# A change to a kernel

A Trainium2 kernel in raw Bass. Each change is traced through the code before it is run; then its result is given, and at the end why.

## The inputs

From the reference program:

~~~python
kernel_name = 'mk_cond_seq_d4_seqx_r8_7ae296'
~~~

The reference program's inputs, by name, type and shape:

~~~text
x: float32 [32, 128, 144]
cond_1152: float32 [32, 144]
L0_cond_g1: float32 [1]
L0_cond_g2: float32 [1]
L0_cond_qkv_w: float32 [432, 144]
L0_cond_qkv_b: float32 [432]
L0_cond_qg: float32 [1]
L0_cond_kg: float32 [1]
L0_cond_proj_w: float32 [144, 144]
L0_cond_proj_b: float32 [144]
L0_cond_fc1_w: float32 [576, 144]
L0_cond_fc1_b: float32 [576]
L0_cond_fc2_w: float32 [144, 576]
L0_cond_fc2_b: float32 [144]
L0_cond_ada_w: float32 [864, 144]
L0_cond_ada_b: float32 [864]
L1_cond_w_qkv: float32 [144, 432]
L1_cond_b_qkv: float32 [432]
L1_cond_w_proj: float32 [144, 144]
L1_cond_b_proj: float32 [144]
L1_cond_w_fc1: float32 [144, 576]
L1_cond_b_fc1: float32 [576]
L1_cond_w_fc2: float32 [576, 144]
L1_cond_b_fc2: float32 [144]
L1_cond_w_ada: float32 [144, 864]
L1_cond_b_ada: float32 [864]
L2_cond_qkv_w: float32 [144, 432]
L2_cond_qkv_b: float32 [432]
L2_cond_out_w: float32 [144, 144]
L2_cond_out_b: float32 [144]
L2_cond_w1: float32 [144, 576]
L2_cond_b1: float32 [576]
L2_cond_w2: float32 [576, 144]
L2_cond_b2: float32 [144]
L2_cond_ada_w: float32 [144, 864]
L2_cond_ada_b: float32 [864]
L3_cond_qkv_w: float32 [144, 432]
L3_cond_qkv_b: float32 [432]
L3_cond_proj_w: float32 [144, 144]
L3_cond_proj_b: float32 [144]
L3_cond_fc1_w: float32 [144, 576]
L3_cond_fc1_b: float32 [576]
L3_cond_fc2_w: float32 [576, 144]
L3_cond_fc2_b: float32 [144]
L3_cond_ada_w: float32 [144, 864]
L3_cond_ada_b: float32 [864]
~~~

## The kernel

This version passes the check below. Parts that the changes do not touch are left out, as marked.

~~~python
from contextlib import ExitStack
import concourse.bass as bass
from concourse import mybir
F32 = mybir.dt.float32
BF16 = mybir.dt.bfloat16
ALU = mybir.AluOpType
ACT = mybir.ActivationFunctionType
AX_X = mybir.AxisListType.X
LAYERS = 4
KINDS = "aaat"
SEQS, TOK, DIM = 32, 128, 144
HEADS = 16
# ... lines 13 to 18 stand in the diff
QKM = 96
QKT = 2 * DIM // QKM
FCT = 5
FCM = [128, 128, 128, 128, 64]
# ... lines 23 to 25 left out
SCORE_ROWS = 120
MAX_ROW = 126
CH = 4
# ... lines 29 to 32 left out
PBUFS = 4
LIN_USES = {
# ... lines 35 to 46 left out
LIN_BANK = {name: use[0] for name, use in LIN_USES.items()}
OF_NEXT = {"T1_0", "T1_1", "QK0", "QK1", "QK2", "Q0", "Q1", "Q2", "Q3", "V0", "V1", "mT0", "mT1"}
def uses_of(this, nxt):
    flips = ["T1_0", "T1_1"] if nxt else []
    qk = ["QK0", "QK1", "QK2"] if nxt == "a" else []
    tok = ["Q0", "Q1", "Q2", "Q3"] if nxt == "t" else []
# ... lines 53 to 62 left out
def use_before(use, this, nxt):
    order = uses_of(this, nxt)
    bank = LIN_BANK[use]
    same = [name for name in order[:order.index(use)] if LIN_BANK[name] == bank]
    if same:
        return same[-1], 0
# ... lines 69 to 78 stand in the diff
    "v_done": 2, "v_ready": 2,
    "score_done": STEPS, "max_done": STEPS, "max_high": GB, "max_low": GB,
# ... lines 81 to 111 left out
def blocks_kernel(nc, t, out):
    ctx = ExitStack()
    with ctx:
        def sb(name, shape, dt=F32):
            return ctx.enter_context(nc.sbuf_tensor(name, shape, dt))
# ... lines 117 to 133 stand in the diff
        stats = [sb(f"stats{i}", [128, GB, 6]) for i in range(2)]
        moments = [sb(f"moments{i}", [128, GB, 2]) for i in range(2)]
        mean_sq = sb("mean_sq", [128, 2, GB])
# ... lines 137 to 146 stand in the diff
        qk_rest = sb("qk_rest", [QKM, QKT, GT])
        q_room = sb("q_room", [128, HEADS * GT // 2])
        k_room = sb("k_room", [128, HEADS * GT // 2])
# ... lines 150 to 156 left out
        p_room = sb("p_room", [128, PBUFS * CH * TOK])
# ... lines 158 to 170 left out
        raw_room = sb("raw_room", [128, 2 * QKT * GT])
        raw2 = raw_room[0:QKM, :].rearrange("p (i t n) -> p i t n", i=2, t=QKT)
# ... lines 173 to 178 stand in the diff
        tok_qkv = v_room[:, 0:GB * 3 * DIM].rearrange("p (b n) -> p b n", b=GB)
        tok_prod = q_room[:, 0:MIX]
        tok_weighted = [k_room[:, 0:MIX], raw_room[:, 0:MIX]]
# ... lines 182 to 188 left out
        cT = sb("cT", [128, SEQS])
        cT_rem = sb("cT_rem", [REM + 1, SEQS])
        c_exp = sb("c_exp", [128, 2, SEQS])
# ... lines 192 to 214 stand in the diff
            if name in TOKEN_ONLY:
                group = group.plus(-FIRST_TOKEN_GROUP)
            n = PER_GROUP[name] if name in PER_GROUP else PER_GROUP_DMA[name]
            value = group.times(unit * n, unit * (n * (1 - ago) + k + 1))
            if group.reg is None and value <= 0:
                return
            eng.wait_ge(S[name], value)
        def start_with(eng, names):
            for name in names:
                eng.sem_inc(S[name], PER_GROUP[name] if name in PER_GROUP else 16 * PER_GROUP_DMA[name])
# ... lines 225 to 229 left out
        def h_read_by(i, kinds):
            if i == 1:
                return "fc1_done", FCT - 1
            return ("v_done", 1) if kinds[0] == "a" else ("tok_done", GB - 1)
        @block.sync
        def _(eng):
# ... lines 236 to 257 stand in the diff
                    eng.dma_start(gates[:, w, :, :].rearrange("p b n -> p (b n)"), src.partition_broadcast(128))\
                       .then_inc(S["gates_loaded"], 16)
            def load_stack(J):
# ... lines 261 to 269 left out
                rows = parts_dram.rearrange("i (s d h) n -> s i d (h n)", s=2, d=HD)
                at = 0
                for i, n in enumerate((3, 2, 1)):
                    src = rows[0, i].rearrange("(o d) n -> o d n", o=1).broadcast_to([n, HD, HEADS * GT])
                    eng.dma_start(q_stack[at * HD:(at + n) * HD, :, :].rearrange("p h n -> p (h n)"), src)\
                       .then_inc(S["stack_loaded"], 16)
                    src = rows[1, 0:3 - i].rearrange("i d n -> i d n")
# ... lines 277 to 281 left out
                eng.sem_inc(setup["carrier"], 1)
# ... lines 283 to 302 left out
            def body(G, l, nxt):
# ... lines 304 to 314 left out
                eng.sem_inc(setup["carrier"], 1)
# ... lines 316 to 322 left out
            eng.wait_ge(setup["out"], 16 * GROUPS)
        @block.gpsimd
        def _(eng):
            start_with(eng, ("qk_low", "tok_weighted", "n1_rstd", "n2_rstd", "mods1", "mods2"))
            eng.memset(ident[:, :], 0.0).then_inc(setup["const"], 1)
            eng.memset(pick[:, :, :], 0.0).then_inc(setup["const"], 1)
            eng.memset(spread[:, :], 0.0).then_inc(setup["const"], 1)
            eng.memset(neg_half[:, :], -0.5).then_inc(setup["const"], 1)
            eng.wait_ge(setup["const"], 4)
            eng.affine_select(out=ident[:, :], in_=ident[:, :], compare_op=ALU.not_equal, fill=1.0,
                              base=0, pattern=[[-1, 128]], channel_multiplier=1).then_inc(setup["const"], 1)
            heads = pick[:, :, :].rearrange("p t (s h) -> p t s h", s=2)
            for a in range(QKM // HEADS):
                eng.affine_select(out=heads, in_=heads, compare_op=ALU.not_equal, fill=1.0, base=-a * HEADS,
                                  pattern=[[0, QKT], [0, 2], [-1, HEADS]], channel_multiplier=1)\
                   .then_inc(setup["const"], 1)
                eng.wait_ge(setup["const"], 6 + a)
            eng.affine_select(out=heads[:, :, 0, :], in_=heads[:, :, 0, :], compare_op=ALU.is_ge, fill=0.0,
                              base=DIM - 1, pattern=[[-QKM, QKT], [0, HEADS]], channel_multiplier=-1)\
               .then_inc(setup["const"], 1)
            eng.affine_select(out=heads[:, :, 1, :], in_=heads[:, :, 1, :], compare_op=ALU.is_ge, fill=0.0,
                              base=-DIM, pattern=[[QKM, QKT], [0, HEADS]], channel_multiplier=1)\
               .then_inc(setup["const"], 1)
            rows = spread[:, :].rearrange("m (s d h) -> m s d h", s=2, d=HD)
# ... lines 347 to 349 left out
            eng.tensor_copy(ident_b[:, :], ident[:, :]).then_inc(setup["const"], 1)
# ... lines 351 to 359 left out
            def rstd_of(J, i):
                need(eng, ("n1_var", "n2_var")[i], J, 2)
                need(eng, ("n1_ready", "n2_ready")[i], J, GB - 1, ago=1)
                eng.tensor_tensor(rstd[i][:, :], var[i][:, :], neg_half[:, :], ALU.pow)\
                   .then_inc(S[("n1_rstd", "n2_rstd")[i]], 1)
# ... lines 365 to 371 left out
            def weight(J, b):
# ... lines 373 to 377 left out
                shape = [128, HEADS, HD, HEADS]
                e = tok_e[:, b % 2, :].rearrange("p (h o k) -> p h o k", h=HEADS, o=1).broadcast_to(shape)
# ... lines 380 to 391 stand in the diff
                    weight(G, 0)
# ... lines 393 to 405 left out
        def _(eng):
            start_with(eng, ("h1_ready_act", "h2_ready_act", "qk_high", "v_ready", "mT_copied", "exp_done",
                             "o_copied", "oT_ready", "gelu_ready", "tok_ready", "tok_exp", "qk_sq", "norm_ln", "norm_exp"))
            for h in range(4):
# ... lines 410 to 461 stand in the diff
                eng.activation(qk_sq[:, T, :], qk_raw[:, T, :], ACT.Square).then_inc(S["qk_sq"], 1)
            def head_norms(J):
                need(eng, "norm_max", J, 0)
                eng.activation(norm_t[:, 0, :], norm2[:, :], ACT.Ln).then_inc(S["norm_ln"], 1)
# ... lines 466 to 468 left out
            def high(J, l, T):
                if T == 0:
                    need(eng, "parts_stored", J, 2, ago=1)
                if l == 0:
                    need(eng, "qk_scaled", J, T)
                    src = qk_fit[:, T, :]
                else:
                    need(eng, "qk_done", J, T)
                    src = lin[LIN_BANK[f"QK{T}"]][0:QKM, :]
# ... lines 478 to 492 left out
            def copy_o(G, b):
# ... lines 494 to 498 left out
                eng.activation(o_feat[:, b % 2, :], o_bank[b % 2][:, :], ACT.Copy).then_inc(S["o_copied"], 1)
            def copy_oT(G, b):
# ... lines 501 to 503 left out
                bank = lin[LIN_BANK[f"OD{b}"]]
                eng.activation(oT_rem[0:REM, b * TOK:(b + 1) * TOK], bank[0:REM, TOK:2 * TOK], ACT.Copy)
                eng.activation(oT[:, b * TOK:(b + 1) * TOK], bank[:, 0:TOK], ACT.Copy).then_inc(S["oT_ready"], 1)
            def token_qkv(J, b):
                need(eng, "tok_done", J, b)
                need(eng, "tok_weighted", J, b, ago=1)
                eng.activation(tok_qkv[:, b, :], lin[LIN_BANK[f"Q{b}"]][:, 0:3 * DIM], ACT.Copy)\
                   .then_inc(S["tok_ready"], 1)
            def token_exp(J, b):
# ... lines 513 to 519 stand in the diff
            for T in range(QKT):
# ... lines 521 to 588 left out
                    token_exp(G.plus(1), 1)
# ... lines 590 to 606 stand in the diff
            eng.memset(silu_rem[:, :], 1.0).then_inc(setup["silu"], 1)
            eng.wait_ge(setup["silu"], 3)
            eng.reciprocal(c_exp[:, 0, :], c_exp[:, 1, :]).then_inc(setup["silu"], 1)
            eng.reciprocal(c_exp_rem[:, 0, :], c_exp_rem[:, 1, :]).then_inc(setup["silu"], 1)
            eng.wait_ge(setup["silu"], 5)
            eng.tensor_tensor(silu[:, :], cT[:, :], c_exp[:, 0, :], ALU.mult).then_inc(setup["silu"], 1)
            eng.tensor_tensor(silu_rem[0:REM, :], cT_rem[0:REM, :], c_exp_rem[:, 0, :], ALU.mult)\
               .then_inc(setup["silu"], 1)
            eng.wait_ge(setup["gain"], 64)
            eng.wait_ge(setup["const"], CONSTS)
# ... lines 617 to 626 stand in the diff
                    if l:
                        ins = eng.tensor_scalar(d[:, :, 1, :], v[:, :, 1, :], 1.0, None, ALU.add)
                    else:
# ... lines 630 to 636 stand in the diff
                pre = ("n1", "n2")[i]
# ... lines 638 to 643 left out
                for b in range(GB):
                    eng.bn_stats(stats[i][:, b, :], x[:, bass.ds(J.in_layer(GB) + b, 1), :].rearrange("p o d -> p (o d)"))\
                       .then_inc(S[pre + "_stats"], 1)
                need(eng, pre + "_stats", J, GB - 1)
                stand_alone(eng)
                for b in range(GB):
                    eng.bn_aggr(moments[i][:, b, :], stats[i][:, b, :]).then_inc(S[pre + "_aggr"], 1)
                need(eng, pre + "_aggr", J, GB - 1)
                if l == 0:
# ... lines 653 to 655 left out
                    eng.tensor_tensor(mean_sq[:, 1, :], mean_sq[:, 0, :], moments[i][:, :, 1], ALU.add)\
                       .then_inc(S[pre + "_var"], 1)
                    need(eng, pre + "_var", J, 1)
                    eng.tensor_scalar(var[i][:, :], mean_sq[:, 1, :], float(DIM), 1e-24, ALU.mult, ALU.max)\
                       .then_inc(S[pre + "_var"], 1)
                else:
                    eng.tensor_scalar(var[i][:, :], moments[i][:, :, 1], 1e-6, None, ALU.add)\
                       .then_inc(S[pre + "_var"], 3)
            def normalise(J, l, i):
                pre = ("n1", "n2")[i]
                need(eng, pre + "_rstd", J, 0)
                need(eng, ("t1_done", "t2_done")[i], J, 1, ago=1)
                for b in range(GB):
                    src = x[:, bass.ds(J.in_layer(GB) + b, 1), :].rearrange("p o d -> p (o d)")
                    if l == 0:
                        ins = eng.tensor_scalar(normed[i][:, b, :], src, rstd[i][:, b:b + 1], None, ALU.mult)
                    else:
# ... lines 673 to 692 stand in the diff
                    need(eng, "qk_scaled", J, QKT - 1, ago=1)
                    need(eng, "qk_sq", J, QKT - 1, ago=1)
                eng.tensor_copy(qk_raw[:, T, :], lin[LIN_BANK[f"QK{T}"]][0:QKM, :]).then_inc(S["qk_taken"], 1)
# ... lines 696 to 905 left out
        def _(eng):
# ... lines 907 to 909 left out
            def bank_of(use, J, this, nxt):
                before, turns = use_before(use, this, nxt)
                if before is not None:
                    _, name, k = LIN_USES[before]
                    need(eng, name, J, k, ago=(use in OF_NEXT) - (before in OF_NEXT) + turns)
# ... lines 915 to 951 stand in the diff
                for T in range(QKT):
                    need(eng, "qk_sq", J, T)
                    ins = eng.matmul(st_bank[0][0:2 * HEADS, :], pick[:, T, :], qk_sq[:, T, :], start=T == 0,
                                     stop=T == QKT - 1)
                ins.then_inc(S["norm_done"], 1)
# ... lines 957 to 963 left out
            def values(J, l, h, **turn):
                bank = bank_of(f"V{h}", J, **turn)
# ... lines 966 to 973 stand in the diff
                if i == 0:
# ... lines 975 to 979 left out
                tok = slice(b * TOK, (b + 1) * TOK)
                for j in range(CH):
                    h = CH * c + j
                    ins = eng.matmul(score_bank[i % 2][:, j * TOK:(j + 1) * TOK], q_stack[0:SCORE_ROWS, h, tok],
                                     k_stack[0:SCORE_ROWS, h, tok], start=True, stop=True)
                ins.then_inc(S["score_done"], 1)
# ... lines 986 to 1019 left out
            def o_to_tokens(G, b):
                need(eng, "o_copied", G, b)
                for c in range(CHUNKS):
                    ins = eng.transpose(o_bank[b % 2][:, c * TOK:(c + 1) * TOK],
                                        o_feat[:, b % 2, c * TOK:(c + 1) * TOK], ident[:, :])
                ins.then_inc(S["o_tok_done"], 1)
            def flip_o(G, b, **turn):
                if turn["this"] == "a":
                    need(eng, "o_normed", G, b)
                    src = o_tok[:, b % 2, :]
                else:
                    need(eng, f"mixed{b}", G, 0)
                    src = mixed[:, b, :]
                bank = bank_of(f"OD{b}", G, **turn)
# ... lines 1034 to 1036 left out
            def token_qkv(J, l, b, **turn):
                if b == 0:
                    need(eng, "h1_ready_act", J, 3)
# ... lines 1040 to 1050 stand in the diff
                for b in range(2):
                    tok = slice((2 * h + b) * TOK, (2 * h + b + 1) * TOK)
                    o = bank[:, b * DIM:(b + 1) * DIM]
                    eng.matmul(o, oT[:, tok], w_o[l][:, :], start=True, stop=False)
# ... lines 1055 to 1068 stand in the diff
                    if b == 0:
                        need(eng, "gelu_ready", G, T)
                    k = 128 if T < FCT - 1 else FCM[T] + 1
# ... lines 1072 to 1083 stand in the diff
            flip_rows(first, 0, 1, **start)
            for T in range(QKT):
# ... lines 1086 to 1094 left out
            def body(G, l, nxt):
# ... lines 1096 to 1149 left out
                for h in range(2):
                    bank = bank_of(f"M{h}", G, **turn)
                    for b in (2 * h, 2 * h + 1):
                        if nxt_kind == "a":
                            scores(J, CHUNKS + 2 * b)
                        ins = down(G, l, bank, b)
# ... lines 1156 to 1158 left out
                                flip_max(J, 0, **turn)
# ... lines 1160 to 1165 stand in the diff
    import concourse.bacc as bacc
    from concourse.bass_utils import run_bass_kernel_spmd
    names = {
        0: ("qkv_w", "qkv_b", "proj_w", "proj_b", "fc1_w", "fc1_b", "fc2_w", "fc2_b", "ada_w", "ada_b"),
        1: ("w_qkv", "b_qkv", "w_proj", "b_proj", "w_fc1", "b_fc1", "w_fc2", "b_fc2", "w_ada", "b_ada"),
        2: ("qkv_w", "qkv_b", "out_w", "out_b", "w1", "b1", "w2", "b2", "ada_w", "ada_b"),
        3: ("qkv_w", "qkv_b", "proj_w", "proj_b", "fc1_w", "fc1_b", "fc2_w", "fc2_b", "ada_w", "ada_b"),
# ... lines 1173 to 1192 stand in the diff
        a = np.ascontiguousarray(a)
# ... lines 1194 to 1199 left out
~~~

## The check

Each version is built for the chip and then run in the instruction-level simulator with its race detector on. The run must end, and the outputs must be finite and agree with the reference within bounds. A version can fail by a data race, a semaphore race, a deadlock, NaN or inf, wrong values, a read of memory that it has not written, or a refusal by the build. The simulator fills memory that was never written with NaN and refuses most reads of bytes that still belong to an earlier tile. The race detector takes semaphore waits and drains, with what follows from them, as order. Queue order serves between TensorE's matmuls and transposes, except in the row-tile case below; on another engine it does not order a compute instruction's write after an earlier compute instruction's read, whatever the distance. It also counts as data races, when nothing orders them, two engines on one PSUM bank and 32-partition quadrant, reads included; two matmuls from different row tiles of one tiling mode into one bank and quadrant; and two Pool instructions in which different Q7 cores both read or both write the same 16 partitions, the cores being counted from each operand's start partition. A wait on an engine's compute instruction covers its earlier compute instructions. Most reads of SBUF or PSUM bytes last written under another tensor's name are refused, padding included.

## Change 1, to the kernel above

~~~diff
--- before.py
+++ after.py
@@ -13,6 +13,9 @@
 HD = DIM // HEADS
 HIDDEN = 4 * DIM
 REM = DIM - 128
+COPIES = 7
+REM_ROWS = COPIES * REM
+MID_ROW, LOW_ROW, BIAS_ROW = 64, 96, 48
 GB = 4
 GT = GB * TOK
 GROUPS = SEQS // GB
@@ -69,10 +72,14 @@
     if this is None:
         return None, 0
     return [name for name in uses_of("a", this) if LIN_BANK[name] == bank][-1], 1
+W_QK, W_V, W_F1 = 0, 2 * DIM, 3 * DIM
+W_COLS = 3 * DIM + HIDDEN
+ONES = 5 + 1
 CONSTS = 4 + 1 + QKM // HEADS + 2 + 1 + 1
 PER_GROUP = {
-    "n1_stats": GB, "n1_aggr": GB, "n1_var": 3, "n1_rstd": 1, "n1_ready": GB,
-    "n2_stats": GB, "n2_aggr": GB, "n2_var": 3, "n2_rstd": 1, "n2_ready": GB,
+    "n1_stats": GB, "n1_aggr": GB, "n1_var": 3, "n1_rstd": 1, "n1_ready": GB + 1,
+    "n2_stats": GB, "n2_aggr": GB, "n2_var": 3, "n2_rstd": 1, "n2_ready": GB + 1,
+    "h1_parts": 4, "h2_parts": 4,
     "t1_done": 2, "t2_done": 2,
     "h1_ready_act": 4, "h1_ready_dve": 4, "h2_ready_act": 4, "h2_ready_dve": 4,
     "qk_done": QKT, "qk_taken": QKT, "qk_high": QKT, "qk_mid": QKT, "qk_low": QKT,
@@ -117,17 +124,13 @@
         def ps(name):
             return ctx.enter_context(nc.psum_tensor(name, [128, 512], F32))
         x = sb("x", [128, SEQS, DIM])
-        w_qk = [sb(f"w_qk{l}", [128, 2 * DIM]) for l in range(LAYERS)]
-        w_qk_rem = [sb(f"w_qk_rem{l}", [REM + 1, 2 * DIM]) for l in range(LAYERS)]
-        w_v = [sb(f"w_v{l}", [128, DIM]) for l in range(LAYERS)]
-        w_v_rem = [sb(f"w_v_rem{l}", [REM + 1, DIM]) for l in range(LAYERS)]
+        w_h = [sb(f"w_h{l}", [128, W_COLS]) for l in range(LAYERS)]
+        w_h_rem = [sb(f"w_h_rem{l}", [128, W_COLS], BF16) for l in range(LAYERS)]
         w_o = [sb(f"w_o{l}", [128, DIM]) for l in range(LAYERS)]
         w_o_rem = [sb(f"w_o_rem{l}", [REM + 1, DIM]) for l in range(LAYERS)]
-        w_f1 = [sb(f"w_f1{l}", [128, HIDDEN]) for l in range(LAYERS)]
-        w_f1_rem = [sb(f"w_f1_rem{l}", [REM + 1, HIDDEN]) for l in range(LAYERS)]
         w_f2 = [sb(f"w_f2{l}", [128, FCT, DIM]) for l in range(LAYERS)]
         mod_main = sb("mod_main", [128, LAYERS, 4, SEQS])
-        mod_rem = sb("mod_rem", [REM, LAYERS, 4, SEQS])
+        mod_rem = sb("mod_rem", [REM_ROWS, LAYERS, 4, SEQS])
         ident = sb("ident", [128, 128])
         ident_b = sb("ident_b", [128, 128], BF16)
         neg_half = sb("neg_half", [128, GB])
@@ -137,10 +140,13 @@
         var = [sb(f"var{i}", [128, GB]) for i in range(2)]
         rstd = [sb(f"rstd{i}", [128, GB]) for i in range(2)]
         normed = [sb(f"normed{i}", [128, GB, DIM]) for i in range(2)]
+        normed_last = [sb(f"normed_last{i}", [128, GB, REM_ROWS]) for i in range(2)]
         mods = [sb(f"mods{i}", [128, 2, GB]) for i in range(2)]
-        mods_rem = [sb(f"mods_rem{i}", [REM, 2, GB]) for i in range(2)]
+        mods_rem = [sb(f"mods_rem{i}", [REM_ROWS, 2, GB]) for i in range(2)]
         hT = [sb(f"hT{i}", [128, GT]) for i in range(2)]
-        hT_rem = [sb(f"hT_rem{i}", [REM + 1, GT]) for i in range(2)]
+        hT_last = [sb(f"hT_last{i}", [REM_ROWS, GT]) for i in range(2)]
+        hT_rem = [sb(f"hT_rem{i}", [128, GT], BF16) for i in range(2)]
+        h_rest = sb("h_rest", [128, GT])
         part_high = sb("part_high", [QKM, QKT, GT], BF16)
         part_mid = sb("part_mid", [QKM, QKT, GT], BF16)
         part_low = sb("part_low", [QKM, QKT, GT], BF16)
@@ -173,6 +179,7 @@
         qk_raw, qk_sq = raw2[:, 0], raw2[:, 1]
         qk_fit = sb("qk_fit", [QKM, QKT, GT])
         norm2 = sb("norm2", [2 * HEADS, GT])
+        mod_last = norm2[0:REM, :].rearrange("p (l i b) -> p l i b", l=LAYERS, i=4)
         norm_y = sb("norm_y_buf", [2 * HEADS, 2, GT])
         norm_t = sb("norm_t_buf", [2 * HEADS, 2, GT])
         MIX = HEADS * HEADS * HD
@@ -192,23 +199,30 @@
         c_exp_rem = sb("c_exp_rem", [REM, 2, SEQS])
         silu = sb("silu", [128, SEQS])
         silu_rem = sb("silu_rem", [REM + 1, SEQS])
+        w_ada = [q_room[:, l * 6 * DIM:(l + 1) * 6 * DIM] for l in range(LAYERS)]
         flat = gelu[:, :, :].rearrange("p t n -> p (t n)")
-        w_ada = flat[:, 0:6 * DIM]
-        w_ada_rem = flat[0:REM + 1, 2 * GT:2 * GT + 6 * DIM]
+        gate_rows = flat[0:SEQS, 0:LAYERS * 2 * DIM].rearrange("b (l n) -> b l n", l=LAYERS)
+        w_ada_rem = [raw_room[0:REM + 1, l * 6 * DIM:(l + 1) * 6 * DIM] for l in range(LAYERS - 1)]
+        w_ada_rem.append(flat[0:REM + 1, LAYERS * 2 * DIM:(LAYERS * 2 + 6) * DIM])
+        w_stage = [k_room[:, l * W_COLS:(l + 1) * W_COLS] for l in range(LAYERS)]
+        w_rest = p_room[:, 0:W_COLS]
+        w_parts = p_room[:, W_COLS:2 * W_COLS].bitcast(BF16).rearrange("p (i n) -> p i n", i=2)
+        copier = sb("copier", [REM, REM_ROWS])
+        part_of = sb("part_of", [128, 3])
         gain = sb("gain", [128, 2])
-        gate_rows = sb("gate_rows", [SEQS, 2, DIM])
         score_bank = [ps(f"score_bank{i}") for i in range(2)]
         st_bank = [ps(f"st_bank{i}") for i in range(2)]
         o_bank = [ps(f"o_bank{i}") for i in range(2)]
         lin = [ps(f"lin{i}") for i in range(2)]
+        mod_banks = (lin, score_bank, st_bank, o_bank)
         lin_b = [lin[i][:, :].bitcast(BF16) for i in range(2)]
         parts_dram = nc.dram_tensor("parts_dram", [3, 2 * DIM, GT], BF16, kind="Internal").ap()
         gates_dram = nc.dram_tensor("gates_dram", [LAYERS, 2, SEQS, DIM], F32, kind="Internal").ap()
         mix_dram = nc.dram_tensor("mix_dram", [GB, HEADS, TOK, HD], F32, kind="Internal").ap()
         S = {name: ctx.enter_context(nc.semaphore(name)) for name in [*PER_GROUP, *PER_GROUP_DMA]}
         setup = {name: ctx.enter_context(nc.semaphore("set_" + name)) for name in (
-            "x", "weights", "c", "ada", "gain", "const", "ones", "c_exp", "silu", "mods_done", "mods_kept",
-            "gates_kept", "gates_stored", "picks", "carrier", "out")}
+            "x", "weights_first", "weights", "stage_clear", "staged", "split", "c", "ada0", "ada1", "ada2", "ada3", "gain", "const", "ones",
+            "clear", "c_exp", "silu", "mods_done", "mods_kept", "gates_kept", "gates_stored", "picks", "carrier", "out")}
         block = ctx.enter_context(nc.Block())
         def need(eng, name, group, k, ago=0):
             unit = 1 if name in PER_GROUP else 16
@@ -236,22 +250,18 @@
             start_with(eng, PER_GROUP_DMA)
             eng.dma_start(cT[:, :], t["cT"][0:128, :]).then_inc(setup["c"], 16)
             eng.dma_start(cT_rem[0:REM, :], t["cT"][128:DIM, :]).then_inc(setup["c"], 16)
+            for l in range(LAYERS):
+                eng.dma_start(w_ada[l], t[f"ada{l}"][0:128, :]).then_inc(setup[f"ada{l}"], 16)
+                eng.dma_start(w_ada_rem[l], t[f"ada{l}"][128:DIM + 1, :]).then_inc(setup[f"ada{l}"], 16)
             for i, name in enumerate(("g1", "g2")):
                 eng.dma_start(gain[:, i:i + 1], t[name].partition_broadcast(128)).then_inc(setup["gain"], 16)
             for i, name in enumerate(("qg", "kg")):
                 eng.dma_start(head_gain[i * HEADS:(i + 1) * HEADS, :], t[name].partition_broadcast(HEADS))\
                    .then_inc(setup["gain"], 16)
-            for l in range(LAYERS):
-                if l:
-                    eng.wait_ge(setup["mods_done"], l)
-                eng.dma_start(w_ada[:, :], t[f"ada_w{l}"][0:128, :]).then_inc(setup["ada"], 16)
-                eng.dma_start(w_ada_rem[0:REM, :], t[f"ada_w{l}"][128:DIM, :]).then_inc(setup["ada"], 16)
-                eng.dma_start(w_ada_rem[REM:REM + 1, :], t[f"ada_b{l}"].rearrange("(o n) -> o n", o=1))\
-                   .then_inc(setup["ada"], 16)
-                eng.wait_ge(setup["gates_kept"], l + 1)
-                eng.dma_start(gates_dram[l].rearrange("w b n -> b w n"), gate_rows[:, :, :])\
-                   .then_inc(setup["gates_stored"], 16)
-            eng.wait_ge(setup["gates_stored"], 16 * LAYERS)
+            eng.wait_ge(setup["gates_kept"], LAYERS)
+            eng.dma_start(gates_dram.rearrange("l w b n -> b (l w) n"), gate_rows[:, :, :].rearrange(
+                "b l (w n) -> b (l w) n", w=2)).then_inc(setup["gates_stored"], 16)
+            eng.wait_ge(setup["gates_stored"], 16)
             def load_gates(J, l):
                 for w in range(2):
                     src = gates_dram[l, w].rearrange("b n -> (b n)")[bass.ds(J.in_layer(GB * DIM), GB * DIM)]
@@ -380,12 +390,12 @@
                 v = tok_qkv[:, b, 2 * DIM:3 * DIM].rearrange("p (o k d) -> p o d k", o=1, d=HD).broadcast_to(shape)
                 eng.tensor_tensor(tok_weighted[b % 2].rearrange("p (h d k) -> p h d k", h=HEADS, d=HD), e, v,
                                   ALU.mult).then_inc(S["tok_weighted"], 1)
-            eng.wait_ge(setup["mods_kept"], 2 * LAYERS)
+            eng.wait_ge(setup["mods_kept"], 2 * LAYERS + 1)
             eng.wait_ge(setup["const"], CONSTS)
-            eng.wait_ge(setup["ones"], 7)
             first = Group(0)
             mods_of(first, 0, 0)
             rstd_of(first, 0)
+            eng.memset(q_room[:, :], 0.0).then_inc(setup["clear"], 1)
             lows(first)
             def body(G, l, nxt):
                 if KINDS[l] == "t":
@@ -410,52 +420,44 @@
                 n = SEQS // 4
                 eng.dma_start(x[:, h * n:(h + 1) * n, :], t["x"][h * n:(h + 1) * n].rearrange("b t d -> t b d"))\
                    .then_inc(setup["x"], 16)
+            eng.dma_start(part_of[:, :], t["part_of"]).then_inc(setup["staged"], 16)
+            eng.wait_ge(setup["stage_clear"], 1)
             for l in range(LAYERS):
-                def load(dst, src):
-                    eng.dma_start(dst, src).then_inc(setup["weights"], 16)
-                def row(a):
-                    return a.rearrange("(o n) -> o n", o=1)
-                load(w_qk[l][:, :], t[f"qk_w{l}"][0:128, :])
-                load(w_qk_rem[l][0:REM, :], t[f"qk_w{l}"][128:DIM, :])
-                load(w_qk_rem[l][REM:REM + 1, :], row(t[f"qk_b{l}"]))
-                load(w_v[l][:, :], t[f"v_w{l}"][0:128, :])
-                load(w_v_rem[l][0:REM, :], t[f"v_w{l}"][128:DIM, :])
-                load(w_v_rem[l][REM:REM + 1, :], row(t[f"v_b{l}"]))
-                load(w_o[l][:, :], t[f"o_w{l}"][0:128, :])
-                load(w_o_rem[l][0:REM, :], t[f"o_w{l}"][128:DIM, :])
-                load(w_o_rem[l][REM:REM + 1, :], row(t[f"o_b{l}"]))
-                load(w_f1[l][:, :], t[f"f1_w{l}"][0:128, :])
-                load(w_f1_rem[l][0:REM, :], t[f"f1_w{l}"][128:DIM, :])
-                load(w_f1_rem[l][REM:REM + 1, :], row(t[f"f1_b{l}"]))
-                load(w_f2[l][:, 0:4, :], t[f"f2_w{l}"][0:512, :].rearrange("(t p) n -> p t n", p=128))
-                load(w_f2[l][0:64, 4, :], t[f"f2_w{l}"][512:HIDDEN, :])
-                load(w_f2[l][64:65, 4, :], row(t[f"f2_b{l}"]))
+                for r in (0, MID_ROW):
+                    src = t[f"h_w{l}"][128:DIM, :].rearrange("(o r) n -> o r n", o=1).broadcast_to([3, REM, W_COLS])
+                    eng.dma_start(w_stage[l][r:r + 3 * REM, :], src).then_inc(setup["staged"], 16)
+                eng.dma_start(w_stage[l][BIAS_ROW:BIAS_ROW + 3, :], t[f"h_w{l}"][DIM, :].partition_broadcast(3))\
+                   .then_inc(setup["staged"], 16)
+                done = setup["weights" if l else "weights_first"]
+                eng.dma_start(w_h[l][:, :], t[f"h_w{l}"][0:128, :]).then_inc(done, 16)
+                eng.dma_start(w_o[l][:, :], t[f"o_w{l}"][0:128, :]).then_inc(done, 16)
+                eng.dma_start(w_o_rem[l][:, :], t[f"o_w{l}"][128:DIM + 1, :]).then_inc(done, 16)
+                eng.dma_start(w_f2[l][:, 0:4, :], t[f"f2_w{l}"][0:512, :].rearrange("(t p) n -> p t n", p=128))\
+                   .then_inc(done, 16)
+                eng.dma_start(w_f2[l][0:65, 4, :], t[f"f2_w{l}"][512:HIDDEN + 1, :]).then_inc(done, 16)
             eng.wait_ge(setup["c"], 32)
             eng.activation(c_exp[:, 0, :], cT[:, :], ACT.Exp, scale=-1.0).then_inc(setup["c_exp"], 1)
             eng.activation(c_exp_rem[:, 0, :], cT_rem[0:REM, :], ACT.Exp, scale=-1.0)\
                .then_inc(setup["c_exp"], 1)
-            eng.wait_ge(setup["mods_done"], 1)
-            eng.activation(gate_rows[:, :, :].rearrange("b w n -> b (w n)"), lin[1][0:SEQS, 0:2 * DIM], ACT.Tanh)\
-               .then_inc(setup["gates_kept"], 1)
-            for l in range(1, LAYERS):
+            for l in range(LAYERS):
                 eng.wait_ge(setup["mods_done"], l + 1)
-                eng.wait_ge(setup["gates_stored"], 16 * l)
-                eng.activation(gate_rows[:, :, :].rearrange("b w n -> b (w n)"), lin[1][0:SEQS, 0:2 * DIM],
-                               ACT.Copy).then_inc(setup["gates_kept"], 1)
+                eng.activation(gate_rows[:, l, :], mod_banks[l][1][0:SEQS, 0:2 * DIM], ACT.Copy if l else ACT.Tanh)\
+                   .then_inc(setup["gates_kept"], 1)
             def modulated(J, i, kinds="aa"):
                 need(eng, ("mods1", "mods2")[i], J, 1)
                 need(eng, ("t1_done", "t2_done")[i], J, 0)
                 name, k = h_read_by(i, kinds)
                 need(eng, name, J, k, ago=1)
+                need(eng, ("h1_parts", "h2_parts")[i], J, 3, ago=1)
                 bank = lin[LIN_BANK[("T1_0", "T2_0")[i]]]
                 for b in range(2):
-                    c = b * 256
-                    eng.activation(hT[i][:, b * TOK:(b + 1) * TOK], bank[:, c:c + TOK], ACT.Identity,
-                                   bias=mods[i][:, 0, b:b + 1], scale=mods[i][:, 1, b:b + 1])\
-                       .then_inc(S[("h1_ready_act", "h2_ready_act")[i]], 1)
-                    eng.activation(hT_rem[i][0:REM, b * TOK:(b + 1) * TOK], bank[0:REM, c + TOK:c + 2 * TOK],
+                    eng.activation(hT_last[i][:, b * TOK:(b + 1) * TOK], bank[0:REM_ROWS, b * 256 + TOK:(b + 1) * 256],
                                    ACT.Identity, bias=mods_rem[i][:, 0, b:b + 1],
                                    scale=mods_rem[i][:, 1, b:b + 1])\
+                       .then_inc(S[("h1_ready_act", "h2_ready_act")[i]], 1)
+                for b in range(2):
+                    eng.activation(hT[i][:, b * TOK:(b + 1) * TOK], bank[:, b * 256:b * 256 + TOK], ACT.Identity,
+                                   bias=mods[i][:, 0, b:b + 1], scale=mods[i][:, 1, b:b + 1])\
                        .then_inc(S[("h1_ready_act", "h2_ready_act")[i]], 1)
             def squares(J, T):
                 need(eng, "qk_taken", J, T)
@@ -513,7 +515,8 @@
                 need(eng, "tok_less", J, b)
                 eng.activation(tok_e[:, b % 2, :], tok_less[:, b % 2, :], ACT.Exp, scale=float(HD) ** -0.5)\
                    .then_inc(S["tok_exp"], 1)
-            eng.wait_ge(setup["ones"], 7)
+            eng.wait_ge(setup["gates_stored"], 16)
+            eng.wait_ge(setup["ones"], ONES)
             eng.wait_ge(setup["const"], CONSTS)
             first = Group(0)
             modulated(first, 0)
@@ -590,17 +593,16 @@
             layers(eng, body)
         @block.vector
         def _(eng):
-            start_with(eng, ("n1_stats", "n1_aggr", "n1_var", "n1_ready", "n2_stats", "n2_aggr", "n2_var",
+            start_with(eng, ("h1_parts", "h2_parts", "n1_stats", "n1_aggr", "n1_var", "n1_ready", "n2_stats", "n2_aggr", "n2_var",
                              "n2_ready", "h1_ready_dve", "h2_ready_dve", "qk_taken", "qk_mid", "max_done",
                              "max_high", "max_low", "o_recip", "o_normed", "proj_gated", "x_attn",
                              "mlp_gated", "x_mlp", "tok_prod", "tok_scores", "tok_max", "tok_less", "tok_sum",
                              "tok_recip", "tok_values", "tok_normed", "qk_rest", "norm_max", "norm_y2", "norm_t", "norm_y", "qk_scaled"))
+            eng.memset(k_room[:, :], 0.0).then_inc(setup["stage_clear"], 1)
             for buf in (hT_rem[0], hT_rem[1], oT_rem):
                 eng.memset(buf[:, :], 1.0).then_inc(setup["ones"], 1)
             eng.memset(gelu[64:128, FCT - 1, :], 1.0).then_inc(setup["ones"], 1)
             eng.memset(v_aug[:, :, :, :], 1.0).then_inc(setup["ones"], 1)
-            eng.memset(k_room[:, :].bitcast(BF16), -1.0).then_inc(setup["ones"], 1)
-            eng.memset(q_room[:, :].bitcast(BF16), 0.0).then_inc(setup["ones"], 1)
             eng.wait_ge(setup["c_exp"], 2)
             eng.tensor_scalar(c_exp[:, 1, :], c_exp[:, 0, :], 1.0, None, ALU.add).then_inc(setup["silu"], 1)
             eng.tensor_scalar(c_exp_rem[:, 1, :], c_exp_rem[:, 0, :], 1.0, None, ALU.add).then_inc(setup["silu"], 1)
@@ -617,10 +619,14 @@
             eng.tensor_scalar(gain[:, :], gain[:, :], float(DIM) ** 0.5, None, ALU.mult).then_inc(setup["picks"], 1)
             eng.tensor_scalar(spread[:, :], spread[:, :], head_gain[:, 0:1], float(HD) ** 0.5, ALU.mult, ALU.mult)\
                .then_inc(setup["picks"], 1)
-            eng.wait_ge(setup["picks"], 2)
+            eng.tensor_copy(copier[:, :].rearrange("p (o n) -> p o n", n=REM), ident[0:REM, 0:REM]
+                            .rearrange("p (o n) -> p o n", o=1).broadcast_to([REM, COPIES, REM]))\
+               .then_inc(setup["picks"], 1)
+            eng.wait_ge(setup["picks"], 3)
             for l in range(LAYERS):
                 eng.wait_ge(setup["mods_done"], l + 1)
-                for main, n, bank in ((mod_main, 128, lin[0][:, 0:128]), (mod_rem, REM, lin[0][0:REM, 128:256])):
+                for main, n, bank in ((mod_main, 128, mod_banks[l][0][:, 0:128]),
+                                      (mod_last, REM, mod_banks[l][0][0:REM, 128:256])):
                     v = bank.rearrange("p (i w b) -> p i w b", i=2, w=2)
                     d = main[:, l, :, :].rearrange("p (i w) b -> p i w b", w=2)
                     eng.tensor_copy(d[:, :, 0, :], v[:, :, 0, :])
@@ -630,7 +636,32 @@
                         eng.tensor_scalar(d[:, 0, 1, :], v[:, 0, 1, :], 1.0, gain[0:n, 0:1], ALU.add, ALU.mult)
                         ins = eng.tensor_scalar(d[:, 1, 1, :], v[:, 1, 1, :], 1.0, gain[0:n, 1:2], ALU.add, ALU.mult)
                     ins.then_inc(setup["mods_kept"], 1)
-            eng.wait_ge(setup["mods_kept"], 2 * LAYERS)
+            eng.wait_ge(setup["staged"], 16 * (1 + 3 * LAYERS))
+            for l in range(LAYERS):
+                if l:
+                    eng.wait_ge(setup["split"], 7 * l)
+                eng.tensor_copy(w_parts[:, 0, :], w_stage[l]).then_inc(setup["split"], 1)
+                eng.wait_ge(setup["split"], 7 * l + 1)
+                eng.tensor_tensor(w_rest, w_stage[l], w_parts[:, 0, :], ALU.subtract).then_inc(setup["split"], 1)
+                eng.tensor_scalar(w_h_rem[l][:, :], w_parts[:, 0, :], part_of[:, 0:1], None, ALU.mult)\
+                   .then_inc(setup["split"], 1)
+                eng.wait_ge(setup["split"], 7 * l + 3)
+                eng.tensor_copy(w_parts[:, 1, :], w_rest).then_inc(setup["split"], 1)
+                eng.wait_ge(setup["split"], 7 * l + 4)
+                eng.tensor_tensor(w_rest, w_rest, w_parts[:, 1, :], ALU.subtract).then_inc(setup["split"], 1)
+                eng.scalar_tensor_tensor(out=w_h_rem[l][:, :], in0=w_parts[:, 1, :], scalar=part_of[:, 1:2],
+                                         in1=w_h_rem[l][:, :], op0=ALU.mult, op1=ALU.add)\
+                   .then_inc(setup["split"], 1)
+                eng.wait_ge(setup["split"], 7 * l + 6)
+                eng.scalar_tensor_tensor(out=w_h_rem[l][:, :], in0=w_rest, scalar=part_of[:, 2:3],
+                                         in1=w_h_rem[l][:, :], op0=ALU.mult, op1=ALU.add)\
+                   .then_inc(setup["split"], 1)
+            eng.wait_ge(setup["mods_done"], LAYERS + 1)
+            eng.tensor_copy(mod_rem[:, :, :, :].rearrange("p l i b -> p (l i b)"), lin[0][0:REM_ROWS, :])\
+               .then_inc(setup["mods_kept"], 1)
+            eng.wait_ge(setup["split"], 7 * LAYERS)
+            eng.memset(k_room[:, :].bitcast(BF16), -1.0).then_inc(setup["ones"], 1)
+            eng.wait_ge(setup["mods_kept"], 2 * LAYERS + 1)
             def stand_alone(eng):
                 eng.sem_inc(setup["carrier"], 1)
             def statistics(J, l, i):
@@ -673,20 +704,41 @@
                         ins = eng.tensor_scalar(normed[i][:, b, :], src, moments[i][:, b, 0:1], rstd[i][:, b:b + 1],
                                                 ALU.subtract, ALU.mult)
                     ins.then_inc(S[pre + "_ready"], 1)
+                need(eng, pre + "_ready", J, GB - 1)
+                eng.tensor_copy(normed_last[i][:, :, :].rearrange("p b (o n) -> p b o n", n=REM),
+                                normed[i][:, :, 128:DIM].rearrange("p b (o n) -> p b o n", o=1)
+                                .broadcast_to([128, GB, COPIES, REM])).then_inc(S[pre + "_ready"], 1)
             def modulated(J, i, kinds="aa"):
                 need(eng, ("mods1", "mods2")[i], J, 1)
                 need(eng, ("t1_done", "t2_done")[i], J, 1)
                 name, k = h_read_by(i, kinds)
                 need(eng, name, J, k, ago=1)
+                ready = S[("h1_ready_dve", "h2_ready_dve")[i]]
                 bank = lin[LIN_BANK[("T1_1", "T2_1")[i]]]
+                for b in range(2, 4):
+                    c = (b - 2) * 256
+                    eng.tensor_scalar(hT_last[i][:, b * TOK:(b + 1) * TOK], bank[0:REM_ROWS, c + TOK:c + 2 * TOK],
+                                      mods_rem[i][:, 1, b:b + 1], mods_rem[i][:, 0, b:b + 1], ALU.mult, ALU.add)\
+                       .then_inc(ready, 1)
                 for b in range(2, 4):
                     c = (b - 2) * 256
                     eng.tensor_scalar(hT[i][:, b * TOK:(b + 1) * TOK], bank[:, c:c + TOK],
                                       mods[i][:, 1, b:b + 1], mods[i][:, 0, b:b + 1], ALU.mult, ALU.add)\
-                       .then_inc(S[("h1_ready_dve", "h2_ready_dve")[i]], 1)
-                    eng.tensor_scalar(hT_rem[i][0:REM, b * TOK:(b + 1) * TOK], bank[0:REM, c + TOK:c + 2 * TOK],
-                                      mods_rem[i][:, 1, b:b + 1], mods_rem[i][:, 0, b:b + 1], ALU.mult, ALU.add)\
-                       .then_inc(S[("h1_ready_dve", "h2_ready_dve")[i]], 1)
+                       .then_inc(ready, 1)
+                done, other = ("h1_parts", "h2_parts")[i], ("h2_parts", "h1_parts")[i]
+                need(eng, ("h1_ready_act", "h2_ready_act")[i], J, 1)
+                need(eng, ("h1_ready_dve", "h2_ready_dve")[i], J, 1)
+                eng.tensor_copy(hT_rem[i][0:BIAS_ROW, :], hT_last[i][0:BIAS_ROW, :])
+                eng.tensor_copy(hT_rem[i][MID_ROW:REM_ROWS, :], hT_last[i][MID_ROW:REM_ROWS, :]).then_inc(S[done], 1)
+                need(eng, done, J, 0)
+                need(eng, other, J, 3, ago=2 if i == 0 else 0)
+                eng.tensor_tensor(h_rest[MID_ROW:REM_ROWS, :], hT_last[i][MID_ROW:REM_ROWS, :],
+                                  hT_rem[i][MID_ROW:REM_ROWS, :], ALU.subtract).then_inc(S[done], 1)
+                need(eng, done, J, 1)
+                eng.tensor_copy(hT_rem[i][MID_ROW:REM_ROWS, :], h_rest[MID_ROW:REM_ROWS, :]).then_inc(S[done], 1)
+                need(eng, done, J, 2)
+                eng.tensor_tensor(hT_rem[i][LOW_ROW:REM_ROWS, :], h_rest[LOW_ROW:REM_ROWS, :],
+                                  hT_rem[i][LOW_ROW:REM_ROWS, :], ALU.subtract).then_inc(S[done], 1)
             def raw(J, T):
                 need(eng, "qk_done", J, T)
                 if T == 0:
@@ -915,37 +967,42 @@
                 return lin[LIN_BANK[use]]
             eng.wait_ge(setup["silu"], 7)
             for l in range(LAYERS):
-                eng.wait_ge(setup["ada"], 48 * (l + 1))
-                if l:
-                    eng.wait_ge(setup["mods_kept"], 2 * l)
-                    eng.wait_ge(setup["gates_kept"], l)
+                eng.wait_ge(setup[f"ada{l}"], 32)
+                shifts, rows = mod_banks[l]
                 for j, k in enumerate((0, 1, 3, 4)):
-                    for m, c0, c1 in ((128, 128 * 0, k * DIM), (REM, 128, k * DIM + 128)):
-                        o = lin[0][0:m, c0 + j * SEQS:c0 + (j + 1) * SEQS]
-                        eng.matmul(o, w_ada[:, c1:c1 + m], silu[:, :], start=True, stop=False)
-                        eng.matmul(o, w_ada_rem[:, c1:c1 + m], silu_rem[:, :], start=False, stop=True)
+                    for m, c0, c1 in ((128, 0, k * DIM), (REM, 128, k * DIM + 128)):
+                        o = shifts[0:m, c0 + j * SEQS:c0 + (j + 1) * SEQS]
+                        eng.matmul(o, w_ada[l][:, c1:c1 + m], silu[:, :], start=True, stop=False)
+                        eng.matmul(o, w_ada_rem[l][:, c1:c1 + m], silu_rem[:, :], start=False, stop=True)
                 for w in range(2):
-                    o = lin[1][0:SEQS, w * DIM:(w + 1) * DIM]
+                    o = rows[0:SEQS, w * DIM:(w + 1) * DIM]
                     c1 = (2 + 3 * w) * DIM
-                    eng.matmul(o, silu[:, :], w_ada[:, c1:c1 + DIM], start=True, stop=False)
-                    ins = eng.matmul(o, silu_rem[:, :], w_ada_rem[:, c1:c1 + DIM], start=False, stop=True)
+                    eng.matmul(o, silu[:, :], w_ada[l][:, c1:c1 + DIM], start=True, stop=False)
+                    ins = eng.matmul(o, silu_rem[:, :], w_ada_rem[l][:, c1:c1 + DIM], start=False, stop=True)
                 ins.then_inc(setup["mods_done"], 1)
+            eng.wait_ge(setup["mods_kept"], 2 * LAYERS)
+            eng.matmul(lin[0][0:REM_ROWS, :], copier[:, :], mod_last[:, :, :, :].rearrange("p l i b -> p (l i b)"),
+                       start=True, stop=True).then_inc(setup["mods_done"], 1)
             def flip_rows(J, i, h, **turn):
                 use = ("T1_", "T2_")[i] + str(h)
-                need(eng, ("n1_ready", "n2_ready")[i], J, 2 * h + 1)
+                need(eng, ("n1_ready", "n2_ready")[i], J, GB)
                 bank = bank_of(use, J, **turn)
                 for b in (0, 1):
                     src = normed[i][:, 2 * h + b, :]
                     eng.transpose(bank[:, b * 256:b * 256 + TOK], src[:, 0:128], ident[:, :])
-                    ins = eng.transpose(bank[0:REM, b * 256 + TOK:(b + 1) * 256], src[:, 128:DIM], ident[:, :])
+                    ins = eng.transpose(bank[0:REM_ROWS, b * 256 + TOK:(b + 1) * 256],
+                                        normed_last[i][:, 2 * h + b, :], ident[:, :])
                 ins.then_inc(S[("t1_done", "t2_done")[i]], 1)
             def queries_keys(J, l, T, **turn):
                 if T == 0:
                     need(eng, "h1_ready_act", J, 3)
                     need(eng, "h1_ready_dve", J, 3)
                 bank = bank_of(f"QK{T}", J, **turn)[0:QKM, :]
-                eng.matmul(bank, w_qk[l][:, T * QKM:(T + 1) * QKM], hT[0][:, :], start=True, stop=False)
-                eng.matmul(bank, w_qk_rem[l][:, T * QKM:(T + 1) * QKM], hT_rem[0][:, :], start=False, stop=True)\
+                cols = slice(W_QK + T * QKM, W_QK + (T + 1) * QKM)
+                eng.matmul(bank, w_h[l][:, cols], hT[0][:, :], start=True, stop=False)
+                if T == 0:
+                    need(eng, "h1_parts", J, 3)
+                eng.matmul(bank, w_h_rem[l][:, cols], hT_rem[0][:, :], start=False, stop=True)\
                    .then_inc(S["qk_done"], 1)
             def head_norms(J):
                 need(eng, "exp_done", J, STEPS - 1, ago=1)
@@ -966,8 +1023,9 @@
                 for b in range(2):
                     tok = slice((2 * h + b) * TOK, (2 * h + b + 1) * TOK)
                     o = bank[:, b * DIM:(b + 1) * DIM]
-                    eng.matmul(o, hT[0][:, tok], w_v[l][:, :], start=True, stop=False)
-                    ins = eng.matmul(o, hT_rem[0][:, tok], w_v_rem[l][:, :], start=False, stop=True)
+                    cols = slice(W_V, W_V + DIM)
+                    eng.matmul(o, hT[0][:, tok], w_h[l][:, cols], start=True, stop=False)
+                    ins = eng.matmul(o, hT_rem[0][:, tok], w_h_rem[l][:, cols], start=False, stop=True)
                 ins.then_inc(S["v_done"], 1)
             def scores(J, i):
                 b, c = divmod(i, CHUNKS)
@@ -1040,11 +1098,11 @@
                     need(eng, "h1_ready_dve", J, 3)
                 bank = bank_of(f"Q{b}", J, **turn)
                 tok = slice(b * TOK, (b + 1) * TOK)
-                for c, w, w_rem in ((slice(0, 2 * DIM), w_qk[l], w_qk_rem[l]),
-                                    (slice(2 * DIM, 3 * DIM), w_v[l], w_v_rem[l])):
-                    eng.matmul(bank[:, c], hT[0][:, tok], w[:, :], start=True, stop=False)
-                    ins = eng.matmul(bank[:, c], hT_rem[0][:, tok], w_rem[:, :], start=False, stop=True)
-                ins.then_inc(S["tok_done"], 1)
+                eng.matmul(bank[:, 0:3 * DIM], hT[0][:, tok], w_h[l][:, 0:3 * DIM], start=True, stop=False)
+                if b == 0:
+                    need(eng, "h1_parts", J, 3)
+                eng.matmul(bank[:, 0:3 * DIM], hT_rem[0][:, tok], w_h_rem[l][:, 0:3 * DIM], start=False, stop=True)\
+                   .then_inc(S["tok_done"], 1)
             def project(G, l, h, **turn):
                 need(eng, "oT_ready", G, 2 * h + 1)
                 bank = bank_of(f"PJ{h}", G, **turn)
@@ -1055,14 +1113,20 @@
                     ins = eng.matmul(o, oT_rem[:, tok], w_o_rem[l][:, :], start=False, stop=True)
                 ins.then_inc(S["proj_done"], 1)
             def up(G, l, T, **turn):
+                def piece(T, w, h, **flags):
+                    cols = slice(W_F1 + T * 128, W_F1 + T * 128 + FCM[T])
+                    return eng.matmul(lin[LIN_BANK[f"F{T}"]][0:FCM[T], :], w[:, cols], h, **flags)
                 if T == 0:
                     need(eng, "h2_ready_act", G, 3)
                     need(eng, "h2_ready_dve", G, 3)
-                bank = bank_of(f"F{T}", G, **turn)[0:FCM[T], :]
-                cols = slice(T * 128, T * 128 + FCM[T])
-                eng.matmul(bank, w_f1[l][:, cols], hT[1][:, :], start=True, stop=False)
-                eng.matmul(bank, w_f1_rem[l][:, cols], hT_rem[1][:, :], start=False, stop=True)\
-                   .then_inc(S["fc1_done"], 1)
+                if T != 1:
+                    bank_of(f"F{T}", G, **turn)
+                    piece(T, w_h[l], hT[1][:, :], start=True, stop=False)
+                if T == 0:
+                    bank_of("F1", G, **turn)
+                    piece(1, w_h[l], hT[1][:, :], start=True, stop=False)
+                    need(eng, "h2_parts", G, 3)
+                piece(T, w_h_rem[l], hT_rem[1][:, :], start=False, stop=True).then_inc(S["fc1_done"], 1)
             def down(G, l, bank, b):
                 o = bank[:, (b % 2) * DIM:(b % 2 + 1) * DIM]
                 for T in range(FCT):
@@ -1072,12 +1136,14 @@
                     ins = eng.matmul(o, gelu[0:k, T, b * TOK:(b + 1) * TOK], w_f2[l][0:k, T, :], start=T == 0,
                                      stop=T == FCT - 1)
                 return ins
-            eng.wait_ge(setup["weights"], 16 * LAYERS * 15)
-            eng.wait_ge(setup["mods_kept"], 2 * LAYERS)
+            eng.wait_ge(setup["weights_first"], 16 * 5)
+            eng.wait_ge(setup["split"], 7 * LAYERS)
+            eng.wait_ge(setup["clear"], 1)
+            eng.wait_ge(setup["mods_kept"], 2 * LAYERS + 1)
             eng.wait_ge(setup["gates_kept"], LAYERS)
-            eng.wait_ge(setup["ones"], 7)
+            eng.wait_ge(setup["ones"], ONES)
             eng.wait_ge(setup["const"], CONSTS)
-            eng.wait_ge(setup["picks"], 2)
+            eng.wait_ge(setup["picks"], 3)
             start = dict(this=None, nxt="a")
             first = Group(0)
             flip_rows(first, 0, 0, **start)
@@ -1160,6 +1226,7 @@
                     ins.then_inc(S["fc2_done"], 1)
                 if nxt_kind == "a":
                     flip_max(J, 1, **turn)
+            eng.wait_ge(setup["weights"], 16 * 5 * (LAYERS - 1))
             layers(eng, body)
 def kernel(**inputs):
     import numpy as np
@@ -1173,20 +1240,25 @@
     }
     mine = ("qkv_w", "qkv_b", "o_w", "o_b", "f1_w", "f1_b", "f2_w", "f2_b", "ada_w", "ada_b")
     arrays = {"x": inputs["x"], "cT": np.asarray(inputs["cond_1152"]).T}
+    part_of = np.zeros((128, 3), np.float32)
+    for part, rows in enumerate(((0, MID_ROW, LOW_ROW), (REM, MID_ROW + REM), (2 * REM,))):
+        for r in rows:
+            part_of[r:r + REM, part] = 1
+        part_of[BIAS_ROW + part, part] = 1
+    arrays["part_of"] = part_of
     for short in ("g1", "g2", "qg", "kg"):
         arrays[short] = inputs[f"L0_cond_{short}"]
     for l, theirs in names.items():
+        w = {}
         for a, b in zip(mine, theirs):
-            w = np.asarray(inputs[f"L{l}_cond_{b}"])
-            w = w.T if l == 0 and w.ndim == 2 else w
-            if a in ("qkv_w", "qkv_b"):
-                qk = w[..., :2 * DIM]
-                if KINDS[l] == "a":
-                    qk = np.swapaxes(qk.reshape(*w.shape[:-1], 2, HEADS, HD), -1, -2).reshape(qk.shape)
-                arrays[f"qk{a[3:]}{l}"] = qk
-                arrays[f"v{a[3:]}{l}"] = w[..., 2 * DIM:]
-            else:
-                arrays[f"{a}{l}"] = w
+            w[a] = np.asarray(inputs[f"L{l}_cond_{b}"])
+            w[a] = w[a].T if l == 0 and w[a].ndim == 2 else w[a]
+        full = {a: np.concatenate([w[f"{a}_w"], w[f"{a}_b"][None]]) for a in ("qkv", "o", "f1", "f2", "ada")}
+        qk, v = full["qkv"][:, :2 * DIM], full["qkv"][:, 2 * DIM:]
+        if KINDS[l] == "a":
+            qk = np.swapaxes(qk.reshape(DIM + 1, 2, HEADS, HD), -1, -2).reshape(qk.shape)
+        arrays[f"h_w{l}"] = np.concatenate([qk, v, full["f1"]], axis=1)
+        arrays[f"o_w{l}"], arrays[f"f2_w{l}"], arrays[f"ada{l}"] = full["o"], full["f2"], full["ada"]
     nc = bacc.Bacc("TRN2", target_bir_lowering=False, num_devices=1)
     feeds, aps = {}, {}
     for name, a in arrays.items():
~~~

### Trace

1. Hunks in order.
 - Constants: COPIES 7, REM_ROWS 112, rows 64/96/48, W_COLS 1008, ONES 6. `n1_ready`/`n2_ready` become 5 per group, and `h1_parts`/`h2_parts` have 4.
 - Buffers: merged `w_h` and bf16 `w_h_rem`; new `normed_last`, `hT_last`, `h_rest`, `copier`, `part_of`; views for setup in `q_room`, `k_room`, `p_room`, `raw_room`, `gelu`, `norm2`. `mod_banks` takes all eight banks.
 - Sync: ada loads per layer, one gates store. Pool: waits, `clear` memset. ACT: staging and weight DMAs, gates, `modulated`. DVE: copier, split, copies, parts. PE: ada loop, copier matmul, flips, QK, V, token, up. Host: packed arrays.

2. View extents. `w_ada` ends at 4*864 = 3456 of 4096 and `w_stage` at 4032 of 4096. `w_parts` ends at 2016 of 2048. `w_ada_rem` uses 2592 of 3072 in `raw_room`, and the fourth lies at `gelu` columns 1152 to 2016, where `gate_rows` ends at 1152 and the ones memset starts at 2048. `mod_last` is 4*4*32 = 512. All fit and are disjoint.

3. Space per partition. Removed: 32256 for weights, 1152 for gates. Added: 24192 for weights, 3584 for `normed_last`, 4096 + 2048 for `hT_last` and `h_rest`, 460 for the small ones; `hT_rem` gives back 2048. The net is about 1 KiB less.

4. Staging counts. DVE clears `k_room` and increments `stage_clear`; ACT waits for it before the DMAs. `staged` gets 1 for `part_of` and 3 per layer, 13 in all, and DVE waits for `16 * (1 + 3 * LAYERS)` = 208. Rows 0:48, 48:51 and 64:112 do not overlap. A 3-D broadcast source into a 2-D destination has the form that `load_stack` already uses. Weights are 5 DMAs a layer: 80 on `weights_first`, 240 on `weights`; every wait is for the full total, as the Trainium skill's DMA page asks.

5. Split loop, l=0: copy (1), wait 1, subtract (2) and scaled part 0 (3), wait 3, copy of `w_rest` (4), wait 4, in-place subtract (5) and part 1 (6), wait 6, part 2 (7). l=1 waits 7 first; l=3 ends at 28. Is there an unordered read after a write? Part 1 reads `w_h_rem`, whose write is increment 3, already waited for. The in-place subtract follows the reader at 4. At the next layer the rewrite of `w_parts[:, 0]` and later `w_rest` follows `7 * l`. Nothing is left open. All operands start at partition 0, so the VectorE quadrant warning does not apply.

6. `k_room` is set to -1 after split 28, so no stage read remains; it makes the sixth `ones`. The earlier five are three buffers, gelu and `v_aug`. The count agrees with ONES.

7. `q_room` clear on Pool: it follows `mods_kept` 9. DVE gives 2 per layer and one more after `mods_done` 5, so all ada matmuls are complete. PE waits for `clear` before any flip, hence no stack DMA can precede the memset. Does PE's wait close a cycle? Pool's `rstd_of` needs only DVE statistics, whose printed prefix waits for nothing behind `clear`.

8. Modulation banks. Layer l writes `mod_banks[l]`; DVE reads member 0, ACT member 1, each after `mods_done` l+1. Two engines never meet on a bank. The copier matmul writes `lin[0]` after `mods_kept` 8, which follows DVE's reads and `picks` 3. DVE then reads lin[0][0:112]; PE's next write there waits for 9. The matmul gives row c*16+r = mod_last[r], the replication needed by `mods_rem`. The Pool lines filling `mods_rem` are left out.

9. Gates: ACT fills four layers, sync stores after `gates_kept` 4, with matching shapes [32, 8, 144]. ACT waits for `gates_stored` 16 before it can reuse `gelu`. The fourth ada remainder was read before `mods_done` 4. Ordered.

10. Product rows. `part_of` puts the high part on weight rows 0, 64, 96, mid on 16, 80, low on 32, bias parts on 48 to 50. `hT_rem` rows 0:48 are high, 64:96 mid, 96:112 low, 48:64 and 112:128 ones. That yields hh, hm, hl, mh, mm, lh and the bias. Rows 51:64 and 112:128 have zero weights from the clear, so NaN cannot enter.

11. `normed_last` is copied after `need(pre_ready, J, GB-1)` and after `t1_done` 1 of the previous group. PE waits for index GB = 4, the fifth increment. `start_with` takes 5 from PER_GROUP. The wait of `rstd_of` on GB-1 ago=1 still covers all four reads of `rstd`.

12. DVE parts. The first two copies follow `h*_ready_act` 1 and `h*_ready_dve` 1, which are now the `hT_last` writes on both engines, since those come first. Then wait 0, subtract, wait 1, copy, wait 2, subtract. Every same-engine read after write and write after read is behind a wait. Start partitions 0, 64, 64, 96 agree between the inputs.

13. `h_rest` is shared by i=0 and i=1, and the waits use ago=2 for one and 0 for the other. Suppose the neighbouring call is h2 of J-1: the ago=2 wait would be too weak. However, `need(eng, done, J, 0)` waits for this call's own DVE copy, which is later than the other call's final subtract. A wait on an engine's compute instruction covers its earlier compute instructions, so the asymmetry is harmless. For J=0 the ago=2 value is 4*(-1)+4 = 0 and returns.

14. Reuse of `hT_last`: ACT waits for parts 3 ago=1; DVE had waited for index 1, after its last reads. `hT_rem` is rewritten after `v_done`, `tok_done` or `fc1_done` 4 ago=1, and the final fc1 remainder piece is its last reader.

15. PE readers. QK T=0 waits for `h1_parts` 3 before the remainder, and V follows on the same engine. Token does so at b=0, with 432 columns within the 512 limit. In `up`, F0 and F1 main pieces open first, then `h2_parts`. If F0 and F1 are in different banks, `first_mm` of one leaves the other's bits. The bank table and the order in `uses_of` are left out; the pairing of the two accumulations suggests two banks, though no printed line shows it. T=1 adds only its remainder. T=2 waits through `bank_of` as before.

16. Host packing: 145 rows of 288+144+576 = 1008 columns match W_QK, W_V, W_F1; ada has 145 rows, f2 577, o 145. The head swap on the concatenated array treats the bias row the same way.

17. Weighing: no fault appears on printed lines. The riskiest new access is the shared `h_rest` write, closed by `need(eng, done, J, 0)`; next is the early F1 accumulation and DVE's new wait on ACT, whose placement in the bodies is unseen. The forecast is a pass.

Verdict before the run: it passes the check (chance of passing: 82 in 100).

### Result

The version passed the check.

## Why change 1 passed

A near version failed with a data race:

~~~text
RaceCondition: Serialization hazard (Pool instruction with Q7 core 0 writing SBUF partitions 96-111 then Pool instruction with Q7 core 6 writing SBUF partitions 96-111): the earlier instruction is Pool instruction #5 and engine Pool is only synchronized with Pool instructions through #4 when the current instruction issues; two Q7 cores both reading, or both writing, the same 16 SBUF partitions at the same time can corrupt data and hang the Pool engine (seen on trn2 hardware). Make the Pool engine wait for the earlier instruction's completion before it issues the current one.
Earlier instruction:
[cut]
~~~

From that version to this one (the hunks that bear on the fault; 4 others are left out):

~~~diff
--- before.py
+++ after.py
@@ -335,5 +335,4 @@
         def _(eng):
             start_with(eng, ("qk_low", "tok_weighted", "n1_rstd", "n2_rstd", "mods1", "mods2"))
-            eng.memset(k_room[96:128, :], 0.0).then_inc(setup["stage_clear"], 1)
             eng.memset(ident[:, :], 0.0).then_inc(setup["const"], 1)
             eng.memset(pick[:, :, :], 0.0).then_inc(setup["const"], 1)
@@ -423,5 +422,5 @@
                    .then_inc(setup["x"], 16)
             eng.dma_start(part_of[:, :], t["part_of"]).then_inc(setup["staged"], 16)
-            eng.wait_ge(setup["stage_clear"], 2)
+            eng.wait_ge(setup["stage_clear"], 1)
             for l in range(LAYERS):
                 for r in (0, MID_ROW):
@@ -600,5 +599,5 @@
                              "mlp_gated", "x_mlp", "tok_prod", "tok_scores", "tok_max", "tok_less", "tok_sum",
                              "tok_recip", "tok_values", "tok_normed", "qk_rest", "norm_max", "norm_y2", "norm_t", "norm_y", "qk_scaled"))
-            eng.memset(k_room[32:64, :], 0.0).then_inc(setup["stage_clear"], 1)
+            eng.memset(k_room[:, :], 0.0).then_inc(setup["stage_clear"], 1)
             for buf in (hT_rem[0], hT_rem[1], oT_rem):
                 eng.memset(buf[:, :], 1.0).then_inc(setup["ones"], 1)
~~~

The tightest place is the clearing of `k_room` before staging. The DMAs fill rows 0:48, 48:51 and 64:112, so 51:64 and 112:128 must be zeroed. Otherwise `eng.tensor_copy(w_parts[:, 0, :], w_stage[l])` reads bytes that were never written, which the simulator refuses.

Here one VectorE instruction, `eng.memset(k_room[:, :], 0.0)`, clears them. ACT's `eng.wait_ge(setup["stage_clear"], 1)` puts the staging DMAs after it.

The near version cleared 32:64 on VectorE and 96:128 on Pool with `eng.memset(k_room[96:128, :], 0.0)`. The message has Q7 core 0 writing partitions 96-111. Cores are counted from the operand's start partition, and that memset starts at 96. The later instruction, with core 6 on 96-111, starts at 0; it is likely `eng.memset(ident[:, :], 0.0)`, which follows with no wait between. The message is cut before it shows either instruction.

The deciding rule comes from the message: two Q7 cores must not both write the same 16 partitions unordered. The GPSIMD page agrees that consecutive Pool instructions are no barrier between cores, although its warning concerns a read of another core's write. Removing the Pool memset takes the hazard away; the VectorE memset widens to all rows in its place, and the wait drops from 2 to 1 to match the single increment left. The one Pool clear the change adds, `q_room[:, :]`, starts at partition 0.

On a chip. No chip run of this version is shown, and a pass in the simulator leaves that open.

The trace in hindsight. Steps 4 and 10 carry the staging part: VectorE clears `k_room`, ACT waits, and rows 51:64 and 112:128 stay zero. Step 7 orders Pool's `q_room` clear against other engines but never compares its start partition with neighbouring Pool instructions, the kind of fault the near run met. Step 13's argument for `h_rest` through `need(eng, done, J, 0)` stands. Step 15 left the banks of F0 and F1 open because the table is not printed; the correct result fits separate banks. Steps 7 and 17 left open waits in unseen bodies; the completed run shows no deadlock there. Step 8 left the `mods_rem` fill unseen.

To carry over. When a setup clear is placed on Pool over a partition slice, count the Q7 cores from that operand's start partition and compare them with the neighbouring Pool instructions that have no wait between; also check that every row the DMAs skip is still cleared before it is read.
